# A change to a kernel

A Trainium2 kernel in Tile. Each change is traced through the code before it is run; then its result is given, and at the end why.

## The inputs

From the reference program:

~~~python
kernel_name = 'mk_xattn_ffn_d2_seqx_r8_12bbb5'
~~~

The reference program's inputs, by name, type and shape:

~~~text
x: float32 [4, 512, 128]
ctx_1024: float32 [4, 32, 128]
L0_xattn_ln_m_g: float32 [128]
L0_xattn_ln_m_b: float32 [128]
L0_xattn_ln_l_g: float32 [128]
L0_xattn_ln_l_b: float32 [128]
L0_xattn_Wq: float32 [128, 1024]
L0_xattn_Wkv: float32 [128, 2048]
L0_xattn_Wout: float32 [1024, 128]
L0_ffn_router_w: float32 [128, 8]
L0_ffn_router_b: float32 [8]
L0_ffn_w1: float32 [8, 128, 1024]
L0_ffn_w2: float32 [8, 512, 128]
L1_xattn_w_q: float32 [128, 128]
L1_xattn_w_kv: float32 [128, 16]
L1_xattn_w_concat: float32 [128, 128]
L1_ffn_Wr: float32 [128, 8]
L1_ffn_Wg: float32 [8, 128, 256]
L1_ffn_Wu: float32 [8, 128, 256]
L1_ffn_Wd: float32 [8, 256, 128]
~~~

## The kernel

This version passes the check below. Parts that the changes do not touch are left out, as marked.

~~~python
from contextlib import ExitStack
import numpy as np
import concourse.bass as bass
import concourse.tile as tile
from concourse import mybir
from concourse._compat import with_exitstack
F32 = mybir.dt.float32
F32R = mybir.dt.float32r
I32 = mybir.dt.int32
BF16 = mybir.dt.bfloat16
AF = mybir.ActivationFunctionType
ALU = mybir.AluOpType
AX = mybir.AxisListType
PSUM = bass.MemoryType.PSUM
DRAM = bass.MemoryType.DRAM
B, S, D = 4, 512, 128
H, DH = 16, 64
CK = 32
NT = S // 128
AHEAD = 6
# ... lines 21 to 41 stand in the diff
for _k, _w in (
    ("id", 128), ("one", 128),
    ("m16", 16), ("desc", 8), ("tri", 64), ("s128", 20), ("j", 128), ("tok", 24), ("slot", 40), ("sel", 128), ("u", 128), ("e0", 1), ("e64", 1),
):
    _C[_k] = slice(_n, _n + _w)
    _n += _w
C_N, C_A = _n, _C["sel"].start
def const_array():
# ... lines 50 to 52 left out
    c[:, _C["one"]] = 1.0
# ... lines 54 to 56 left out
    for h in range(4):
        c[64 + h, _C["sel"].start + h * CK : _C["sel"].start + (h + 1) * CK] = 1.0
# ... lines 59 to 66 left out
class Ordered:
    class Engine:
        def __init__(self, tc, eng):
            self.tc, self.eng, self.last = tc, eng, None
        def __getattr__(self, k):
            f = getattr(self.eng, k)
            def call(*a, **kw):
                r = f(*a, **kw)
                ins = getattr(r, "ins", None)
                if ins is not None:
                    if self.last is not None:
                        self.tc.add_manual_dep(
                            ins, self.last.name,
                            mybir.DependencyInfo(mybir.DependencyClass.NoSync, mybir.DependencyReason.DATA),
                            reason="kept in the order of calls",
                        )
                    self.last = ins
                return r
            return call
    def __init__(self, tc, nc, engines):
        self._nc = nc
        for e in engines:
            setattr(self, e, Ordered.Engine(tc, getattr(nc, e)))
    def __getattr__(self, k):
        return getattr(self._nc, k)
# ... lines 92 to 95 left out
):
    nc = tc.nc
    E = ctx.enter_context
    ET = mybir.EngineType
    pass
    one = E(tc.tile_pool(name="one", bufs=1))
    p2 = E(tc.tile_pool(name="p2", bufs=2))
    dr = E(tc.tile_pool(name="dr", bufs=1, space=DRAM))
    psS = E(tc.tile_pool(name="psS", bufs=3, space=PSUM))
    psC = E(tc.tile_pool(name="psC", bufs=2, space=PSUM))
    psV = E(tc.tile_pool(name="psV", bufs=1, space=PSUM))
    psM = E(tc.tile_pool(name="psM", bufs=2, space=PSUM))
    def bank(pool, tag):
        return pool.tile([128, 512], F32, name=f"ps{tag}", tag=tag)
    fill = [(psM, "m")]
    def fbank():
        return bank(*fill[0])
    now = [0]
    todo = {}
    def at(hs, f, *args):
        assert hs >= now[0]
        todo.setdefault(hs, []).append((lambda: f(*args)) if args else f)
    def later(k, f, *args):
        at(now[0] + k, f, *args)
    def tick():
        q = todo.get(now[0], [])
        while q:
            q.pop(0)()
        todo.pop(now[0], None)
        now[0] += 1
    def drain():
        while todo:
            tick()
# ... lines 129 to 149 left out
    def bc(ap, shape):
        return ap.to_broadcast(shape)
    def rsqrt(v, n):
        y = p2.tile([128, NT], F32, name="ln_rs", tag="ln_rs")[:, :n]
        t = p2.tile([128, NT], F32, name="ln_t", tag="ln_t")[:, :n]
        nc.vector.tensor_copy(t, v.bitcast(I32))
        nc.vector.tensor_scalar(y.bitcast(I32), t, -0.5, 1597463007.0, ALU.mult, ALU.add)
        for _ in range(3):
            nc.vector.scalar_tensor_tensor(t, y, -0.5, y, ALU.mult, ALU.mult)
            nc.vector.tensor_tensor(t, t, v, ALU.mult)
            nc.vector.scalar_tensor_tensor(y, t, 1.5, y, ALU.add, ALU.mult)
        return y
    def layer_norm(dst, src, n, twice=False):
        st = {}
        def stats():
            t = p2.tile([128, NT, 6], F32, name="ln_st", tag="ln_st")
            mv = p2.tile([128, NT, 2], F32, name="ln_mv", tag="ln_mv")
            for i in range(n):
                nc.vector.bn_stats(t[:, i, :], src[:, i, :])
            for i in range(n):
                nc.vector.bn_aggr(mv[:, i, :], t[:, i, :])
            ve = p2.tile([128, NT], F32, name="ln_ve", tag="ln_ve")
            if twice:
                nc.vector.tensor_scalar(ve[:, :n], mv[:, :n, 1], 1.0 + EPS, EPS * EPS, ALU.mult, ALU.add)
            else:
                nc.vector.tensor_scalar(ve[:, :n], mv[:, :n, 1], EPS, None, ALU.add)
            st["mv"], st["rs"] = mv, rsqrt(ve[:, :n], n)
        def apply():
            mv, rs = st["mv"], st["rs"]
            if "exp" not in mark and "coarse" in mark:
                nb = p2.tile([128, NT], F32, name="ln_nb", tag="ln_ve")
                nc.vector.scalar_tensor_tensor(nb[:, :n], mv[:, :n, 0], -1.0, rs, ALU.mult, ALU.mult)
                for i in range(n):
                    nc.scalar.activation(dst[:, i, :], src[:, i, :], AF.Identity, bias=nb[:, i : i + 1], scale=rs[:, i : i + 1])
                return
            for i in range(n):
                ins = nc.vector.tensor_scalar(
                    dst[:, i, :], src[:, i, :], mv[:, i, 0:1], rs[:, i : i + 1],
                    ALU.subtract, ALU.mult,
                )
# ... lines 190 to 195 stand in the diff
            nc.tensor.transpose(ps[:, i * 128 : (i + 1) * 128], z[:, i, :], ident)
        return ps
    xs = one.tile([128, B * NT, 128], F32, name="xs")
    cst = one.tile([128, C_A], F32, name="cst")
    def load_x(b):
        ld = nc.sync.dma_start(xs[:, b * NT : (b + 1) * NT, :], x[b].rearrange("(t p) d -> p t d", p=128))
        if b:
            held(ld, "third")
    cx = one.tile([128, NT, 128], F32, name="cx", tag="rec")[:, 0:1, :]
# ... lines 205 to 207 left out
    ident, ones = cst[:, _C["id"]], cst[:, _C["one"]]
    ones32 = ones[:, 0:32]
    gb = one.tile([128, 4], F32, name="gb")
    for i, p in enumerate((llg, llb, lmg, lmb)):
        (nc.sync if i < 2 else nc.gpsimd).dma_start(gb[:, i : i + 1], p.rearrange("(p o) -> p o", o=1))
    rws = one.tile([128, NE], F32, name="rws")
    rbs = one.tile([128, NE], F32, name="rbs")
    wrs = one.tile([128, NE], F32, name="wrs")
# ... lines 216 to 221 stand in the diff
    Wt = [(whi[:, i, :], wlo[:, i, :]) for i in range(3)]
    NS = 4
    big = one.tile([128, NS * 4096], F32R, name="big")
    stk = big.rearrange("p (s k i c) -> p s k i c", s=NS, k=4, i=2)
    RA, RB, LA, LB = ([stk[:, s, k] for s in range(NS)] for k in range(4))
    Ahi = one.tile([128, B, H, CK], F32R, name="Ahi")
    Alo = one.tile([128, B, H, CK], F32R, name="Alo")
    vcz = [one.tile([128, H, DH], F32, name=f"vcz{i}") for i in range(2)]
    vcd = dr.tile([B, CK, H, DH], F32, name="vcd")
    dens = [dr.tile([4, 512], F32, name=f"den{i}") for i in range(2)]
    with tc.tile_pool(name="raw", bufs=1) as raw:
# ... lines 233 to 239 left out
        def split_w(i, c, eng, key=None):
            ins = nc.scalar.copy(whi[:, i, c], wraw[:, i, c])
            if key:
                held(ins, key)
            sub_hi(eng, wlo[:, i, c], wraw[:, i, c], whi[:, i, c])
        lat, V, mcx = {}, {}, {}
        def prep_batch(b):
            z = one.tile([128, NT, 128], F32, name="lnz", tag="lnz")
            n1 = layer_norm(z, xs[:, b * NT : (b + 1) * NT, :], NT, True)
            st = {}
            def tr():
                st["ps"] = transposed(z)
            def ev():
                hi = p2.tile([128, 512], F32R, name="lathi", tag="lathi")
# ... lines 254 to 263 left out
        def proj_q(b, pr):
            s = (b * 8 + pr) % NS
            sl = slice(pr * 128, pr * 128 + 128)
            ra, rb_ = RA[s], RB[s]
# ... lines 268 to 315 left out
        def prep_ctx():
# ... lines 317 to 319 left out
            ch = raw.tile([128, 128], F32R, name="ch")
# ... lines 321 to 323 left out
            def tr():
# ... lines 325 to 377 left out
                def f():
                    ps = bank(psC, "c")
                    for i in range(n):
                        mm(ps[:, i * (z - a) * CK : (i + 1) * (z - a) * CK], lat[b][0][:, (t + i) * 128 : (t + i) * 128 + 128],
                           Ahi[:, b, a:z, :].rearrange("p h k -> p (h k)"))
                    nc.vector.tensor_reduce(
                        m[:, a:z, t : t + n].rearrange("p h t -> p t h"),
                        ps[:, 0 : n * (z - a) * CK].rearrange("p (t h k) -> p t h k", t=n, k=CK), AX.X, ALU.max, negate=True
                    )
# ... lines 387 to 394 left out
                def f():
                    ps = bank(psC, "c")
                    mm(ps, RA[s][:, i, t * 128 : t * 128 + 128], LA[s][:, i, :])
                    nc.vector.tensor_reduce(mc[:, i, t : t + 1], ps, AX.X, ALU.max, negate=True)
# ... lines 399 to 417 left out
        acc, osb, P4, half, psvs = {}, {}, {}, {}, {}
        def s_tile(b, pr, i, kt):
            s = (b * 8 + pr) % NS
            ps = bank(psS, "s")
            ks = slice(kt * 128, kt * 128 + 128)
# ... lines 423 to 425 left out
            P = pP.tile([128, 512], F32, name="P", tag="P")
            mark["exp"] = nc.scalar.activation(P, ps, AF.Exp, scale=DH ** -0.5)
            return P
        def ctx_tile(b, g):
# ... lines 430 to 435 left out
            P = p2.tile([128, 512], F32, name="P4", tag="P4")
# ... lines 437 to 443 left out
                a = pA.tile([128, 512], F32, name="acc", tag="acc")
# ... lines 445 to 451 left out
        def av(b, pr, kt, Ps):
# ... lines 453 to 456 left out
            for i in range(2):
                hh = (pr % 2) * 2 + i
                mm(psv[i * 64 : i * 64 + 64, :], v[:, kt, hh * 64 : hh * 64 + 64], Ps[i], kt == 0, False)
            for i in range(2):
                accum(b, pr * 2 + i, kt, Ps[i])
            if kt == 3:
                p4 = P4[(b, pr // 2)]
                mm(psv, vcz[b % 2][:, pr * 2 : pr * 2 + 2, :].rearrange("p h d -> p (h d)"), p4, False, True)
                o = pO.tile([128, 512], F32, name="osb", tag="osb")
                nc.scalar.copy(o, psv)
                osb[(b, pr)] = o
                for i in range(2):
                    h = pr * 2 + i
                    j = slice(CK * (h % 4), CK * (h % 4) + CK)
                    a = acc[(b, h)]
                    eng = nc.vector if b == B - 1 and h >= 14 else nc.gpsimd
                    eng.tensor_tensor(a[j, :], a[j, :], p4[j, :], ALU.add)
        def den(b, g, L=(3, 8, 9)):
            ps = fbank()
            for j in range(4):
                mm(ps[32 * j : 32 * j + 32, :], ones32, acc.pop((b, g * 4 + j)))
            r = one.tile([128, 512], F32, name="rec", tag="rec")
            nc.scalar.copy(r, ps)
            q = p2.tile([128, 16], F32, name="rq", tag="rq")
            for j in range(4):
                nc.sync.dma_start(
                    q[32 * j : 32 * j + 32, :], r[32 * j : 32 * j + 1, :].rearrange("o (c k) -> o c k", k=16)
                )
            R = [p2.tile([128, 512], F32, name="R", tag="R") for _ in range(2)]
            d = dens[g % 2]
            def rc():
                nc.vector.reciprocal(q, q)
                nc.sync.dma_start(d.rearrange("j (c k) -> (j c) k", k=16), q)
# ... lines 490 to 499 stand in the diff
            ps = fbank()
            for t in range(NT):
                for pp in range(2):
                    o = osb[(b, g * 2 + pp)]
                    mm(ps[:, t * 128 : t * 128 + 128], o[:, t * 128 : t * 128 + 128], wo[:, g * 2 + pp, :],
                       pp == 0, pp == 1)
            xt = xs[:, b * NT : (b + 1) * NT, :].rearrange("p t d -> p (t d)")
            later(1, lambda: nc.vector.tensor_tensor(xt, ps, xt, ALU.add))
# ... lines 508 to 523 left out
        drain()
        proj_q(0, 0)
        cfs[4]()
        sraw = one.tile([128, 512], F32, name="sraw", tag="rec")[:, 0 : C_N - C_A]
# ... lines 528 to 531 left out
        def stacks(k):
            cp = nc.scalar.copy if k else nc.vector.tensor_copy
            fs = (
# ... lines 535 to 542 left out
        fs = coarse(0, 0)
        for f in fs[:-2] + ctx_max(0, 0, 4) + fs[-2:]:
            f()
        drain()
# ... lines 547 to 563 left out
    pO = E(tc.tile_pool(name="pO", bufs=4))
    pP = E(tc.tile_pool(name="pP", bufs=10))
    pA = E(tc.tile_pool(name="pA", bufs=6))
    sm = E(tc.tile_pool(name="sm", bufs=1))
    bufs, scat = {}, {}
    bufs, scat = {}, {}
    class Route:
        def __init__(self, key, bs, w, bias, topk):
            self.key, self.bs, self.w, self.bias, self.topk = key, bs, w, bias, topk
            self.n = len(bs) * NT
            self.ntl = self.n * topk + NE - 1
            self.N = self.n * 128
            bufs[key] = (
                dr.tile([self.N, 128], F32, name=f"zd{key}"),
                dr.tile([topk * self.N + self.ntl * 128, 128], F32, name=f"yd{key}"),
# ... lines 579 to 592 stand in the diff
                ps = fbank()
                for t in range(NT):
                    mm(ps[:, t * NE : t * NE + NE], st["zT"][:, t * 128 : t * 128 + 128], self.w)
                i = self.bs.index(b) * NT
                dst = self.lg[:, i : i + NT, :]
                pl = ps[:, 0 : NT * NE].rearrange("p (t e) -> p t e", e=NE)
                if self.bias is None:
# ... lines 600 to 606 stand in the diff
            m = sm.tile([128, n, 1], F32, name="mx", tag="mx", bufs=2)
            nc.vector.tensor_reduce(m[:, :, 0], src, AX.X, ALU.max)
            q = sm.tile([128, n, NE], F32, name="q", tag="q", bufs=2)
            nc.vector.tensor_tensor(q, src, bc(m, [128, n, NE]), ALU.is_equal)
            nc.vector.tensor_tensor(q, q, desc, ALU.mult)
            k = sm.tile([128, n, 1], F32, name="k", tag="k", bufs=2)
            nc.vector.tensor_reduce(k[:, :, 0], q, AX.X, ALU.max)
            O = sm.tile([128, n, NE], F32, name="O", tag="O", bufs=2)
            nc.vector.tensor_tensor(O, q, bc(k, [128, n, NE]), ALU.is_equal)
            return m, O
        def choose(self):
            n, lg = self.n, self.lg
            m1, O1 = self.top(lg)
            self.Os = [O1]
            if self.topk == 1:
                ex = sm.tile([128, n, NE], F32, name="ex", tag="q", bufs=2)
                nc.vector.tensor_tensor(ex, lg, bc(m1, [128, n, NE]), ALU.subtract)
                nc.scalar.activation(ex, ex, AF.Exp)
                self.ex = ex
                self.Ot = sm.tile([128, n, NE], BF16, name="Ot", tag="Ot")
                nc.vector.tensor_copy(self.Ot, O1)
            else:
                l2 = sm.tile([128, n, NE], F32, name="l2", tag="l2")
                nc.vector.scalar_tensor_tensor(l2, O1, -3.0e38, lg, ALU.mult, ALU.add)
                m2, O2 = self.top(l2)
                self.Os.append(O2)
                d = sm.tile([128, n], F32, name="dl", tag="dl")
                nc.vector.tensor_tensor(d, m2[:, :, 0], m1[:, :, 0], ALU.subtract)
                nc.scalar.activation(d, d, AF.Exp)
                self.ex = d
                self.Ot = sm.tile([128, n, NE], BF16, name="Ot", tag="Ot")
                nc.vector.tensor_tensor(self.Ot, O1, O2, ALU.add)
        def counts(self):
# ... lines 640 to 642 left out
            N = n * NE
# ... lines 644 to 648 left out
        def weights(self):
# ... lines 650 to 664 left out
        def places(self):
            n, ntl, ps = self.n, self.ntl, self.ps
# ... lines 667 to 678 left out
            pr = ps[:, 0 : n * NE].rearrange("p (t e) -> p t e", e=NE)
            nc.vector.tensor_tensor(rk, pr, bc(base, [128, n, NE]), ALU.add)
            self.pos = []
            for O in self.Os:
                w = sm.tile([128, n, NE], F32, name="pw", tag="q", bufs=2)
                nc.vector.tensor_tensor(w, rk, O, ALU.mult)
                pf = sm.tile([128, n, 1], F32, name="pf", tag="pf", bufs=2)
                nc.vector.tensor_reduce(pf[:, :, 0], w, AX.X, ALU.add)
                hi = sm.tile([128, n, 1], F32, name="hi", tag="hi", bufs=2)
                nc.vector.tensor_scalar(hi, pf, 1.0 / 128, -0.498046875, ALU.mult, ALU.add)
                nc.vector.tensor_scalar(hi, hi, 12582912.0, -12582912.0, ALU.add, ALU.add)
                nc.vector.scalar_tensor_tensor(pf, hi, -128.0, pf, ALU.mult, ALU.add)
                self.pos.append((hi, pf))
            end = sm.tile([128, 1, NE], F32, name="end", tag="end")
            nc.vector.scalar_tensor_tensor(end, nt, 128.0, base, ALU.mult, ALU.add)
            te = pA.tile([128, 512], F32, name="te", tag="acc")[0:1, 0 : ntl * NE].rearrange("p (j e) -> p j e", e=NE)
            jj = cst[0:1, _C["slot"]][:, 0:ntl, None]
            nc.vector.tensor_tensor(te, bc(end[0:1], [1, ntl, NE]), bc(jj, [1, ntl, NE]), ALU.is_lt)
            tf = sm.tile([1, ntl], F32, name="tf", tag="tf")
            nc.vector.tensor_reduce(tf, te, AX.X, ALU.add)
            self.ti = one.tile([1, ntl], I32, name=f"ti{self.key}")
            nc.vector.tensor_scalar(self.ti, tf, float(NE - 1), None, ALU.min)
        def invert(self):
            n, ntl, N = self.n, self.ntl, self.N
            st = {}
            def chunk(k, c):
                hi, lo = self.pos[k]
                ts = slice(c * NT, c * NT + NT)
                if k + c == 0:
                    st["ps"] = fbank()
                T = sm.tile([128, NT, ntl], F32, name="T", tag="T", bufs=2)
# ... lines 710 to 716 stand in the diff
                       k == self.topk - 1 and c * NT + t == n - 1)
            def ids():
                v = sm.tile([128, ntl], F32, name="v", tag="iv")
                nc.vector.tensor_copy(v, st["ps"][:, 0:ntl])
                m = sm.tile([128, ntl], F32, name="m", tag="im")
                nc.vector.tensor_scalar(m, v, 0.0, None, ALU.is_equal)
                nc.vector.scalar_tensor_tensor(m, cst[:, _C["slot"]][:, 0:ntl], float(self.topk * N), m, ALU.add, ALU.mult)
                nc.vector.scalar_tensor_tensor(m, v, -1.0, m, ALU.add, ALU.add)
                self.dst = one.tile([128, ntl], I32, name=f"dst{self.key}")
                nc.vector.tensor_copy(self.dst, m)
                if self.topk == 2:
                    nc.vector.tensor_scalar(m, v, float(N), float(-N), ALU.is_gt, ALU.mult)
                    nc.vector.tensor_tensor(v, v, m, ALU.add)
                nc.vector.tensor_scalar(v, v, -1.0, 0.0, ALU.add, ALU.max)
# ... lines 731 to 741 stand in the diff
                skip_runtime_bounds_check_because="the expert number is clamped to 0..7 where it is computed",
# ... lines 743 to 749 stand in the diff
                    out=xt[j // LD][:, j % LD, :], out_offset=None, in_=zd,
                    in_offset=bass.IndirectOffsetOnAxis(ap=r.src[:, j : j + 1], axis=0),
                )
        def X(j):
            if j >= r.ntl:
                return
            ps = bank(psM, "m")
            nc.tensor.transpose(ps[:, 0:128], xt[j // LD][:, j % LD, :], ident)
            xx = p2.tile([128, 4, 128], F32R, name="xx", tag="P4")
            xh, xl = xx[:, 0], xx[:, 1]
            nc.scalar.copy(xh, ps[:, 0:128])
            sub_hi(nc.vector, xl, ps[:, 0:128], xh)
            xT[j] = (xh, xl)
        def Hs(j):
            if j >= r.ntl:
                return
            e, xx = es[j], xT.pop(j)
            h = [bank(psS, "s") for _ in range(nch // 2)]
            for c, ps in enumerate(h):
                mm3(ps, xx, (wh(e, c), wl(e, c)))
            a = h[0][:, 0:F]
            g = h[1] if nch == 4 else h[0][:, F : 2 * F]
# ... lines 772 to 778 stand in the diff
            else:
                nc.vector.scalar_tensor_tensor(th, th, 0.5, g, ALU.mult, ALU.mult)
            act[j] = th
        def T(j):
            if not 0 <= j < r.ntl:
                return
            th = act.pop(j)
            ps = bank(psM, "m")
            for c in range(nch):
                nc.tensor.transpose(ps[:, c * 128 : c * 128 + 128], th[:, c * 128 : c * 128 + 128], ident)
            aTs[j] = aT = pP.tile([128, 512], F32, name="aT", tag="P")[:, 0:F]
            nc.scalar.copy(aT, ps[:, 0:F])
        def Y(j):
            if not 0 <= j < r.ntl:
                return
            aT = aTs.pop(j)
# ... lines 795 to 801 stand in the diff
            ).ins
# ... lines 803 to 821 stand in the diff
        def load():
            for k in range(r.topk):
                yg.append(pA.tile([128, NT, 128], F32, name="yg", tag="acc"))
                ld = nc.sync.dma_start(
                    yg[k], bufs[r.key][1][k * r.N + i * 128 : k * r.N + i * 128 + 512, :].rearrange("(t p) d -> p t d", p=128)
                ).ins
                for ins in scat[r.key]:
                    tc.add_manual_dep(
                        ld, ins.name,
# ... lines 831 to 841 stand in the diff
    VW = [vcz[b // 2][:, (b % 2) * 8 : (b % 2) * 8 + 8, :].rearrange("p a c -> p (a c)") for b in range(B)]
    m16 = bc(cst[:, _C["m16"]][:, :, None], [128, H, CK])
    def prep_l1():
        st = {}
        fs = []
        def a():
            t = one.tile([128, 8, 128], F32, name="l1in", tag="wo")
# ... lines 849 to 853 left out
        def b_():
            ps = fbank()
            nc.tensor.transpose(ps[:, 0:128], st["cx"], ident)
            nc.tensor.transpose(ps[:, 128:256], st["wq"], ident)
            st["cT"] = one.tile([128, 512], F32, name="cT1", tag="rec")
            nc.scalar.copy(st["cT"][:, 0:256], ps[:, 0:256])
            wt = st["cT"][:, 256:512].rearrange("p (i h c) -> p i h c", i=2, c=8)
            for i in range(2):
                nc.vector.tensor_copy(wt[:, i], bc(st["wk"][:, None, i * 8 : i * 8 + 8], [128, 16, 8]))
        def c():
            ps = fbank()
            for i in range(2):
                mm(ps[:, i * 128 : i * 128 + 128], st["cT"][:, 256 + i * 128 : 384 + i * 128], st["cT"][:, 0:128])
            kv = one.tile([128, 512], F32, name="kv1", tag="latf")[:, 0:256]
            nc.scalar.copy(kv, ps[:, 0:256])
            st["kv"] = kv.rearrange("p (a b k) -> p a b k", a=2, b=B)
        fs += [a, None, b_, None, c, None]
        def d(b, i):
            bd = pA.tile([128, H, CK], F32, name="bd", tag="acc")
            nc.vector.tensor_tensor(bd, bc(st["kv"][:, i, b, None, :], [128, H, CK]), m16, ALU.mult)
            st[("bd", i, b)] = bd
        def e(b):
            ps = fbank()
# ... lines 877 to 879 left out
        def f(b):
            ps = fbank()
            bd = st[("bd", 1, b)]
            for j in range(4):
                mm(ps[:, j * 128 : j * 128 + 128], bd[:, j * 4 : j * 4 + 4, :].rearrange("p h k -> p (h k)"), st["wc"])
            nc.scalar.copy(VW[b], ps)
        for b in range(B):
            fs += [lambda b=b: d(b, 0), lambda b=b: d(b, 1), lambda b=b: e(b), lambda b=b: f(b)]
# ... lines 888 to 908 stand in the diff
            q["m"] = sm.tile([128, H, 1], F32, name="mx1", tag="mx1", bufs=2)
            nc.vector.tensor_reduce(q["m"][:, :, 0], s3, AX.X, ALU.max)
            q["P"] = pA.tile([128, H, CK], F32, name="P1", tag="acc")
            nc.vector.tensor_tensor(q["P"], s3, bc(q["m"], [128, H, CK]), ALU.subtract)
            nc.scalar.activation(q["P"], q["P"], AF.Exp, scale=8.0 ** -0.5)
        def su():
            d = sm.tile([128, H, 1], F32, name="sm1", tag="sm1", bufs=2)
# ... lines 916 to 922 stand in the diff
            for j in range(4):
                nc.tensor.transpose(ps[:, j * 128 : j * 128 + 128], Pf[:, j * 128 : j * 128 + 128], ident)
            q["T"] = pA.tile([128, 512], F32, name="PT", tag="acc")
            nc.scalar.copy(q["T"], ps)
        def o():
            q["o"] = fbank()
            for j in range(4):
# ... lines 930 to 936 stand in the diff
    def split_to(hi, lo, raw_, eng):
        nc.scalar.copy(hi, raw_)
        sub_hi(eng, lo, raw_, hi)
    def stage(e):
# ... lines 941 to 952 left out
    def wd_load():
        nc.scalar.dma_start(
            we["t"][:, 4096:6144].rearrange("p (e c d) -> p e c d", e=NE, c=2), Wd.rearrange("e (c p) d -> p e c d", p=128)
        )
    def gu_load():
        v = [p2.tile([128, NT, 256], F32, name=f"gu{i}", tag="V").rearrange("p a c -> p (a c)") for i in range(2)]
        v.append(one.tile([128, 8, 128], F32, name="gu2", tag="wo").rearrange("p a c -> p (a c)"))
        r = [p2.tile([128, 512], F32, name=f"gu{i}", tag="R") for i in (3, 4)]
# ... lines 961 to 971 left out
    units = [(b, g) for b in range(B) for g in range(4)]
# ... lines 973 to 979 left out
    drain()
    r0 = [Route(f"0{i}", bs, rws, rbs, 1) for i, bs in enumerate(GROUPS)]
    def run_at(h, fs, step=1):
# ... lines 983 to 986 left out
    def at_list(h, ks, fs):
        for k, f in zip(ks, fs):
            at(h + k, f)
# ... lines 990 to 1031 left out
    for u in range(len(units)):
        slot(u)
        h0 = base + u * 16
        if u == 8:
            at_list(h0, (0, 5, 6, 8), r0[0].logits(0))
        if u == 11:
            at_list(h0, (0, 5, 6, 8), r0[0].logits(1))
        if u == 12:
            route_tail(r0[0], h0 + 2, 2)
        if u == 14:
            at_list(h0 + 8, (0, 5, 6, 8), r0[1].logits(2))
# ... lines 1043 to 1052 left out
        b, g = units[u]
        for n in range(8):
            pp, kt = divmod(n, 4)
            pr = g * 2 + pp
            if n == 3:
                ctx_tile(b, g)
            Ps = [s_tile(b, pr, i, kt) for i in range(2)]
            pend.append((b, pr, kt, Ps))
            tick()
            if len(pend) > 1:
                av(*pend.pop(0))
            tick()
    while pend:
# ... lines 1066 to 1131 stand in the diff
    "L0_ffn_w2", "L1_xattn_w_q", "L1_xattn_w_kv", "L1_xattn_w_concat", "L1_ffn_Wr", "L1_ffn_Wg",
    "L1_ffn_Wu", "L1_ffn_Wd",
]
def kernel(**inputs):
    import concourse.bacc as _bacc
# ... lines 1137 to 1139 left out
    for name in _INS:
        a = np.ascontiguousarray(inputs[name])
        arrays[f"in_{name}_dram"] = a
        args.append(nc.dram_tensor(f"in_{name}_dram", a.shape, mybir.dt.from_np(a.dtype), kind="ExternalInput").ap())
    c = const_array()
    arrays["in_const_dram"] = c
    args.append(nc.dram_tensor("in_const_dram", c.shape, F32, kind="ExternalInput").ap())
    args.append(nc.dram_tensor("out_0_dram", (B, S, D), F32, kind="ExternalOutput").ap())
# ... lines 1148 to 1151 left out
~~~

## The check

Each version is built for the chip and then run in the instruction-level simulator with its race detector on. The run must end, and the outputs must be finite and agree with the reference within bounds. A version can fail by a data race, a semaphore race, a deadlock, NaN or inf, wrong values, a read of memory that it has not written, or a refusal by the build. The simulator fills memory that was never written with NaN and refuses most reads of bytes that still belong to an earlier tile. Tile gives a tile its slot at its first write; tiles of one tag take their slots in the order in which the code first writes them, while other ready work may be reordered; a deadlock over slots is found when the kernel is built. The race detector takes semaphore waits and drains, with what follows from them, as order. Queue order serves between TensorE's matmuls and transposes, except in the row-tile case below; on another engine it does not order a compute instruction's write after an earlier compute instruction's read, whatever the distance. It also counts as data races, when nothing orders them, two engines on one PSUM bank and 32-partition quadrant, reads included; two matmuls from different row tiles of one tiling mode into one bank and quadrant; and two Pool instructions in which different Q7 cores both read or both write the same 16 partitions, the cores being counted from each operand's start partition. A wait on an engine's compute instruction covers its earlier compute instructions. Most reads of SBUF or PSUM bytes last written under another tensor's name are refused, padding included.

## Change 1, to the kernel above

~~~diff
--- before.py
+++ after.py
@@ -21,21 +21,11 @@
 NE = 8
 EPS = 1e-5
 GROUPS = ((0, 1), (2, 3))
-SCHED = dict(
-    ord=("vector", "tensor", "gpsimd", "scalar"),
-    out14=3, out15=10, wd=14, lg3=(12, 13, 14, 15), rB=(16, 17, 18, 19, 21, 22, 24),
-    l1=[12, 13, 14] + [16 + i for i in range(16)], gu=33, p0=False, p1=False,
-    f0A=[2 * i for i in range(17)],
-    sA=dict(
-        load=(0, 0), add=(4, 5), prep=((5, 6, 7), (9, 10, 12)),
-        tile=((8, 10, 12, 14), (16, 18, 20, 22)), lg=((22, 23, 24, 25), (30, 31, 32, 33)), route=(34, 35, 36, 37, 39, 40, 41, 42, 43)),
-    f0B=[0, 2, 4, 6, 9, 13, 17, 21, 25, 29, 31, 33, 35, 37, 39, 41, 43],
-    sB=dict(
-        load=(0, 0), add=(4, 5), prep=((5, 6, 7), (9, 10, 12)),
-        tile=((8, 10, 12, 14), (16, 18, 20, 22)), lg=((22, 23, 24, 25), (30, 31, 32, 33)), route=(34, 35, 36, 37, 39, 40, 41, 42, 43)),
-    f1A=[0, 1, 2, 3, 4, 5, 6, 9, 12, 15, 18, 21, 24, 27, 29, 31, 33, 34, 35, 36, 37, 39, 41, 43, 44],
-    finA=((3, 6), (8, 10)),
-    f1B=list(range(40)),
+PAT = (
+    [2] * 4 + [3] * 20,
+    [0, 0, 0, 4, 4, 4, 5, 6, 6, 6, 6, 6, 6, 6, 6, 6, 6],
+    [0, 0, 0, 0, 0, 4] + [4] * 30,
+    [0] * 8 + [1] * 20,
 )
 _C = {}
 _n = 0
@@ -190,6 +180,30 @@
                 if i == 0:
                     pin(ins)
         return stats, apply
+    def norm_by_tile(alloc, src):
+        t = p2.tile([128, NT, 6], F32, name="ln_st", tag="ln_st")
+        mv = p2.tile([128, NT, 2], F32, name="ln_mv", tag="ln_mv")
+        st = {}
+        def stat(i):
+            nc.vector.bn_stats(t[:, i, :], src[:, i, :])
+        def dev():
+            for i in range(NT):
+                nc.vector.bn_aggr(mv[:, i, :], t[:, i, :])
+            st["rs"] = p2.tile([128, NT], F32, name="ln_rs", tag="ln_rs")
+            ve = p2.tile([128, NT], F32, name="ln_ve", tag="ln_ve")
+            nc.vector.tensor_scalar(ve, mv[:, :, 1], EPS, None, ALU.add)
+            nc.gpsimd.tensor_tensor(st["rs"], ve, nhalf, ALU.pow)
+        def apply():
+            rs = st["rs"]
+            dst = alloc()
+            nb = p2.tile([128, NT], F32, name="ln_nb", tag="ln_t")
+            nc.vector.scalar_tensor_tensor(nb, mv[:, :, 0], -1.0, rs, ALU.mult, ALU.mult)
+            for i in range(NT):
+                if i % 2:
+                    nc.scalar.activation(dst[:, i, :], src[:, i, :], AF.Identity, bias=nb[:, i : i + 1], scale=rs[:, i : i + 1])
+                else:
+                    nc.vector.tensor_scalar(dst[:, i, :], src[:, i, :], mv[:, i, 0:1], rs[:, i : i + 1], ALU.subtract, ALU.mult)
+        return stat, dev, apply
     def transposed(z):
         ps = fbank()
         for i in range(NT):
@@ -216,6 +230,8 @@
     wo = one.tile([128, 8, 128], F32, name="wo", tag="wo")
     selm = one.tile([128, 128], F32R, name="selm")
     before, every = one.tile([128, 128], BF16, name="before"), one.tile([128, 128], BF16, name="every")
+    nhalf = one.tile([128, NT], F32, name="nhalf")
+    nc.gpsimd.memset(nhalf, -0.5)
     wp = one.tile([128, 6144], F32R, name="wp", tag="wp")
     whi = wp[:, 0:3072].rearrange("p (i c) -> p i c", i=3)
     wlo = wp[:, 3072:6144].rearrange("p (i c) -> p i c", i=3)
@@ -490,10 +506,13 @@
                 for pp in range(2):
                     for i in range(2):
                         nc.sync.dma_start(R[pp][i * 64 : i * 64 + 64, :], d[pp * 2 + i].partition_broadcast(64))
-            later(L[0], rc)
+            if L:
+                later(L[0], rc)
             def mul(pp):
                 o = osb[(b, g * 2 + pp)]
                 nc.vector.tensor_tensor(o, o, R[pp], ALU.mult)
+            if not L:
+                return [lambda: None, rc, lambda: mul(0), lambda: mul(1)]
             later(L[1], mul, 0)
             later(L[2], mul, 1)
         def outproj(b, g):
@@ -579,14 +598,21 @@
             )
             scat[key] = []
             self.lg = sm.tile([128, self.n, NE], F32, name=f"lg{key}", tag="lg", bufs=2)
-        def logits(self, b):
-            z = one.tile([128, NT, 128], F32, name="zr", tag="lnz")
-            s, a = layer_norm(z, xs[:, b * NT : (b + 1) * NT, :], NT)
+        def logits(self, b, late=False):
             st = {}
+            def z():
+                st["n"] = one.tile([128, NT, 128], F32, name="zr", tag="lnz")
+                return st["n"]
+            src = xs[:, b * NT : (b + 1) * NT, :]
+            s, a = None, None
+            if late:
+                stat, s, a = norm_by_tile(z, src)
+            else:
+                s, a = layer_norm(z(), src, NT)
             def tr():
                 i = self.bs.index(b) * 512
-                nc.sync.dma_start(bufs[self.key][0][i : i + 512, :].rearrange("(t p) d -> p t d", p=128), z)
-                ps = transposed(z)
+                nc.sync.dma_start(bufs[self.key][0][i : i + 512, :].rearrange("(t p) d -> p t d", p=128), st["n"])
+                ps = transposed(st["n"])
                 st["zT"] = pA.tile([128, 512], F32, name="zT", tag="acc")
                 nc.scalar.copy(st["zT"], ps)
             def lg():
@@ -600,7 +626,7 @@
                     nc.vector.tensor_copy(dst, pl)
                 else:
                     nc.vector.tensor_tensor(dst, pl, bc(self.bias[:, None, :], [128, NT, NE]), ALU.add)
-            return [s, a, tr, lg]
+            return ([stat] if late else []) + [s, a, tr, lg]
         def top(self, src):
             n = self.n
             desc = bc(cst[:, None, _C["desc"]], [128, n, NE])
@@ -710,7 +736,7 @@
                 nc.vector.tensor_tensor(T, bc(hi[:, ts], [128, NT, ntl]), bc(cst[:, None, _C["j"]][:, :, 0:ntl], [128, NT, ntl]), ALU.is_equal)
                 tok = cst[:, _C["tok"]][:, k * n + c * NT : k * n + c * NT + NT, None]
                 nc.vector.tensor_tensor(T, T, bc(tok, [128, NT, ntl]), ALU.mult)
-                Q = sm.tile([128, NT, 128], F32, name="Q", tag="Q")
+                Q = pA.tile([128, NT, 128], F32, name="Q", tag="acc")
                 nc.vector.tensor_tensor(Q, bc(lo[:, ts], [128, NT, 128]), bc(cst[:, None, _C["j"]], [128, NT, 128]), ALU.is_equal)
                 for t in range(NT):
                     mm(st["ps"][:, 0:ntl], Q[:, t, :], T[:, t, :], k + c + t == 0,
@@ -731,11 +757,11 @@
                 self.src = one.tile([128, ntl], I32, name=f"src{self.key}")
                 nc.vector.tensor_copy(self.src, v)
             return [lambda k=k, c=c: chunk(k, c) for k in range(self.topk) for c in range(len(self.bs))] + [ids]
-    def ffn(r, wh, wl, wd, nch, pool=False):
+    def ffn(r, wh, wl, wd, nch, pool=lambda j: False, ahead=()):
         zd, yd = bufs[r.key]
         LD = 4
         F = nch * 128
-        es, xt, xT, act, aTs = [], {}, {}, {}, {}
+        es, xt, xT, act, aTs, done = [], {}, {}, {}, {}, set()
         def regs():
             _, v = nc.values_load_multi_w_load_instructions(
                 r.ti[0:1, :], engines=[mybir.EngineType.PE], min_val=0, max_val=NE - 1,
@@ -743,7 +769,8 @@
             )
             es.extend(v)
         def load(j):
-            if j < r.ntl:
+            if j < r.ntl and j not in done and hasattr(r, "src"):
+                done.add(j)
                 if j % LD == 0:
                     xt[j // LD] = pP.tile([128, LD, 128], F32, name="xt", tag="P")
                 nc.gpsimd.indirect_dma_start(
@@ -772,7 +799,7 @@
             th = pP.tile([128, 512], F32, name="th", tag="P")[:, 0:F]
             nc.scalar.activation(th, a, AF.Tanh, scale=0.5)
             nc.vector.scalar_tensor_tensor(th, th, 1.0, a, ALU.add, ALU.mult)
-            if pool:
+            if pool(j):
                 gs = pP.tile([128, 512], F32, name="gs", tag="P")[:, 0:F]
                 nc.scalar.activation(gs, g, AF.Copy, scale=0.5)
                 nc.gpsimd.tensor_tensor(th, th, gs, ALU.mult)
@@ -795,7 +822,7 @@
             py = bank(psV, "v")
             for c in range(nch):
                 mm(py[:, 0:128], aT[:, c * 128 : c * 128 + 128], wd(es[j], c), c == 0, c == nch - 1)
-            y = pO.tile([128, 512], F32, name="y", tag="osb")[:, 0:128]
+            y = sm.tile([128, 128], F32, name="y", tag="y", bufs=4)
             nc.scalar.copy(y, py[:, 0:128])
             ins = nc.gpsimd.indirect_dma_start(
                 out=yd, out_offset=bass.IndirectOffsetOnAxis(ap=r.dst[:, j : j + 1], axis=0), in_=y, in_offset=None,
@@ -803,19 +830,21 @@
             tc.declare_no_dep(ins, group=r.key, reason="every slot has a row of its own")
             tc.add_to_no_dep_group(r.key, ins)
             scat[r.key].append(ins)
+        def begin():
+            for j in range(AHEAD):
+                load(j)
+            regs()
+            X(0)
+            X(1)
         def step(j):
-            if j == 0:
-                for i in range(AHEAD):
-                    load(i)
-                regs()
-                X(0)
-                X(1)
-            load(j + AHEAD)
-            Hs(j)
-            T(j - 1)
-            X(j + 2)
-            Y(j - 2)
-        return [lambda j=j: step(j) for j in range(r.ntl + 2)]
+            def h():
+                if j + AHEAD < r.ntl:
+                    load(j + AHEAD)
+                elif ahead and 0 <= j + AHEAD - r.ntl < AHEAD:
+                    ahead[0](j + AHEAD - r.ntl)
+                Hs(j)
+            return [h, lambda: T(j - 1), lambda: X(j + 2), lambda: Y(j - 2)]
+        return load, begin, [step(j) for j in range(r.ntl + 2)]
     def combine(r, b):
         i = r.bs.index(b) * NT
         yg = []
@@ -831,11 +860,10 @@
                         mybir.DependencyInfo(mybir.DependencyClass.Sync, mybir.DependencyReason.DATA),
                         reason="a token's rows may come from any of the scatters",
                     )
-        def add():
-            for t in range(NT):
-                xt = xs[:, b * NT + t, :]
-                for y, w in zip(yg, r.wts):
-                    nc.vector.scalar_tensor_tensor(xt, y[:, t, :], w[:, i + t : i + t + 1], xt, ALU.mult, ALU.add)
+        def add(t):
+            xt = xs[:, b * NT + t, :]
+            for y, w in zip(yg, r.wts):
+                nc.vector.scalar_tensor_tensor(xt, y[:, t, :], w[:, i + t : i + t + 1], xt, ALU.mult, ALU.add)
         return [load, add]
     Mh = Ahi.rearrange("p b h k -> p b (h k)")
     Ml = Alo.rearrange("p b h k -> p b (h k)")
@@ -888,21 +916,23 @@
         return fs
     def attn1_prep(b):
         st = {}
-        z = pA.tile([128, NT, 128], F32, name="z1", tag="acc")
-        s, a = layer_norm(z, xs[:, b * NT : (b + 1) * NT, :], NT)
+        def z():
+            st["n"] = pA.tile([128, NT, 128], F32, name="z1", tag="acc")
+            return st["n"]
+        stat, s, a = norm_by_tile(z, xs[:, b * NT : (b + 1) * NT, :])
         def tr():
-            st["ps"] = transposed(z)
+            st["ps"] = transposed(st["n"])
             zh = p2.tile([128, 512], F32R, name="zh", tag="lathi")
             nc.scalar.copy(zh, st["ps"])
             zl = p2.tile([128, 512], F32R, name="zl", tag="latlo")
             sub_hi(nc.vector, zl, st["ps"], zh)
             st["z"] = (zh, zl)
-        return st, [s, a, tr, None]
-    def attn1_tile(st, b, t):
+        return st, [stat, s, a, tr]
+    def attn1_tile(st, b, t, pool):
         ts = slice(t * 128, t * 128 + 128)
         q = {}
         def s():
-            q["s"] = fbank()
+            q["s"] = bank(psS, "s")
             mm3(q["s"], (st["z"][0][:, ts], st["z"][1][:, ts]), (Mh[:, b], Ml[:, b]))
         def mx():
             s3 = q["s"].rearrange("p (h k) -> p h k", k=CK)
@@ -916,7 +946,7 @@
             nc.vector.tensor_reduce(d[:, :, 0], q["P"], AX.X, ALU.add)
             rc = sm.tile([128, H, 1], F32, name="rc1", tag="rc1", bufs=2)
             nc.vector.reciprocal(rc, d)
-            nc.vector.tensor_tensor(q["P"], q["P"], bc(rc, [128, H, CK]), ALU.mult)
+            (nc.gpsimd if pool else nc.vector).tensor_tensor(q["P"], q["P"], bc(rc, [128, H, CK]), ALU.mult)
         def tr():
             ps = fbank()
             Pf = q["P"].rearrange("p h k -> p (h k)")
@@ -930,7 +960,7 @@
                 mm(q["o"][:, 0:128], q["T"][:, j * 128 : j * 128 + 128], VW[b][:, j * 128 : j * 128 + 128], j == 0, j == 3)
             xt = xs[:, b * NT + t, :]
             nc.vector.tensor_tensor(xt, q["o"][:, 0:128], xt, ALU.add)
-        return [(0, s), (1, mx), (3, su), (5, tr), (6, o)]
+        return [s, mx, su, tr, o]
     we = {}
     def space():
         we["t"] = one.tile([128, 6144], F32, name="we", tag="wp")
@@ -1066,66 +1096,123 @@
         av(*pend.pop(0))
     fill[0] = (psC, "c")
     mark.pop("exp")
-    def steps(h, fs, ks):
-        for f, k in zip(fs, ks):
-            at(h + k, f)
-        return h + ks[len(fs) - 1] + 1
-    def second(i, h, k):
+    drain()
+    nc = Ordered(tc, nc, ("tensor", "vector", "scalar", "gpsimd"))
+    def weave(steps, chain, pat):
+        chain = list(chain)
+        for j, fs in enumerate(steps):
+            n = pat[j] if j < len(pat) else 0
+            for i, f in enumerate(fs):
+                f()
+                for _ in range((i + 1) * n // len(fs) - i * n // len(fs)):
+                    if chain:
+                        g = chain.pop(0)
+                        if g:
+                            g()
+        for g in chain:
+            if g:
+                g()
+    def par(*fs):
+        return lambda: [f() for f in fs]
+    def second(i, pool):
         r = Route(f"1{i}", GROUPS[i], wrs, None, 2)
-        for n, b in enumerate(r.bs):
-            cm = combine(r0[i], b)
-            at(h + k["load"][n], cm[0])
-            at(h + k["add"][n], cm[1])
-            st, fs = attn1_prep(b)
-            at_list(h, k["prep"][n], fs)
+        cm = {b: combine(r0[i], b) for b in r.bs}
+        pr = {}
+        lg = {}
+        tiles = []
+        pre = {}
+        for b in r.bs:
+            st, (stat, dev, app, tr) = attn1_prep(b)
+            load, add = cm[b]
+            pre[b] = [lambda t=t, add=add, stat=stat: (add(t), stat(t)) for t in range(NT)] + [dev, app, tr]
             for t in range(NT):
-                for o, f in attn1_tile(st, b, t):
-                    at(h + k["tile"][n][t] + o, f)
-            at_list(h, k["lg"][n], r.logits(b))
-        at_list(h, k["route"], [r.choose, r.counts, r.weights, r.places] + r.invert())
-        return r
-    def finish(r, h, ks):
-        for b, (k0, k1) in zip(r.bs, ks):
-            cm = combine(r, b)
-            at(h + k0, cm[0])
-            at(h + k1, cm[1])
-            at(h + k1 + 1, lambda b=b: nc.sync.dma_start(
-                out[b].rearrange("(t p) d -> p t d", p=128), xs[:, b * NT : (b + 1) * NT, :]))
+                tiles.append((b, t, attn1_tile(st, b, t, pool)))
+        a, z = r.bs
+        out_ = [cm[b][0] for b in r.bs], pre[a]
+        ch = []
+        n = len(tiles)
+        pb = list(pre[z])
+        post = []
+        for k in range(n + 3):
+            if k < n:
+                s, mx = tiles[k][2][0:2]
+                ch.append(par(s, mx))
+            if 0 <= k - 1 < n:
+                ch.append(tiles[k - 1][2][2])
+            if 0 <= k - 2 < n:
+                ch.append(tiles[k - 2][2][3])
+            if 0 <= k - 3 < n:
+                b, t, q = tiles[k - 3]
+                if b not in lg:
+                    lg[b] = r.logits(b, True)
+                ch.append(lambda q=q, t=t, stat=lg[b][0]: (q[4](), stat(t)))
+                if t == NT - 1 and b == a:
+                    post = lg[b][1:]
+            for _ in range(2):
+                if pb:
+                    ch.append(pb.pop(0))
+            if post:
+                ch.append(post.pop(0))
+        ch += post + lg[z][1:]
+        rt = [r.choose, r.counts, r.weights, r.places] + r.invert()
+        return r, out_[0], out_[1], ch, rt
     W0 = (wcol(2048, 0), wcol(2048, 1024), wdn(512, 0), 4)
     W1 = (wcol(1024, 0), wcol(1024, 512), wdn(256, 4096), 2)
-    K = SCHED
-    h = now[0]
-    nc = Ordered(tc, nc, K["ord"])
-    den(*units[15])
+    def now_(f, *a):
+        f(*a)
+        drain()
     for e in range(4, 8):
         w1_split(e, nc.vector)
         if e % 2:
             w2_load(e - 1)
-    at(h + K["out14"], outproj, *units[14])
-    at(h + K["out15"], outproj, *units[15])
-    at(h + K["wd"], wd_load)
-    at_list(h, K["lg3"], r0[1].logits(3))
-    at_list(h, K["rB"], [r0[1].choose, r0[1].counts, r0[1].weights, r0[1].places] + r0[1].invert())
-    at_list(h, K["l1"], [f for f in prep_l1() if f])
-    at(h + K["gu"], gu_load)
-    h1 = steps(h, ffn(r0[0], *W0, pool=K["p0"]), K["f0A"])
-    while now[0] < h1:
-        tick()
-    ra = second(0, h1, K["sA"])
-    h2 = steps(h1, ffn(r0[1], *W0, pool=K["p1"]), K["f0B"])
-    while now[0] < h2:
-        tick()
+    wd_load()
+    ld_b, begin_b, st_b = None, None, None
+    fB = {}
+    load, begin, st = ffn(r0[0], *W0, ahead=(lambda j: fB["f"][0](j),))
+    dn = den(*units[15], L=None)
+    chain = [dn[0], None, None, dn[1], None, None, None, dn[2], dn[3], lambda: now_(outproj, *units[14]), lambda: now_(outproj, *units[15])]
+    lg = r0[1].logits(3, True)
+    chain += [lambda: [lg[0](t) for t in range(NT)]] + lg[1:]
+    chain += [r0[1].choose, r0[1].counts, r0[1].weights, r0[1].places] + r0[1].invert()
+    fB["f"] = ffn(r0[1], *W0, pool=lambda j: True)
+    l1 = [f for f in prep_l1() if f]
+    chain += l1 + [gu_load]
+    begin()
+    weave(st, chain, PAT[0])
+    load, begin, st = fB["f"]
+    ra, lds, pre, ch, rt = second(0, True)
+    for f in lds:
+        f()
+    begin()
+    weave(st, pre + ch + rt, PAT[1])
     for e in range(NE):
         gu_split(e)
-    rb_ = second(1, h2, K["sB"])
-    h3 = steps(h2, ffn(ra, *W1), K["f1A"])
-    while now[0] < h3:
-        tick()
-    finish(ra, h3, K["finA"])
-    steps(h3, ffn(rb_, *W1), K["f1B"])
-    drain()
-    finish(rb_, now[0], ((0, 1), (0, 1)))
-    drain()
+    rb_, lds, pre, ch, rt = second(1, True)
+    for f in lds:
+        f()
+    fb = ffn(ra, *W1)
+    fb[1]()
+    weave(fb[2], pre + ch + rt, PAT[2])
+    fc = ffn(rb_, *W1)
+    fc[1]()
+    fin = []
+    for b in ra.bs:
+        cm = combine(ra, b)
+        fin.append((cm, b))
+    for cm, b in fin:
+        cm[0]()
+    def store(b):
+        nc.sync.dma_start(out[b].rearrange("(t p) d -> p t d", p=128), xs[:, b * NT : (b + 1) * NT, :])
+    ch = []
+    for cm, b in fin:
+        ch += [lambda cm=cm, t=t: cm[1](t) for t in range(NT)] + [lambda b=b: store(b)]
+    weave(fc[2], ch, PAT[3])
+    for b in rb_.bs:
+        cm = combine(rb_, b)
+        cm[0]()
+        for t in range(NT):
+            cm[1](t)
+        store(b)
 _INS = [
     "x", "ctx_1024", "L0_xattn_ln_m_g", "L0_xattn_ln_m_b", "L0_xattn_ln_l_g", "L0_xattn_ln_l_b",
     "L0_xattn_Wq", "L0_xattn_Wkv", "L0_xattn_Wout", "L0_ffn_router_w", "L0_ffn_router_b", "L0_ffn_w1",
~~~

### Trace

1. Hunks, in order.
- `SCHED` becomes `PAT`, four lists of counts.
- `norm_by_tile` is new: p2 tags `ln_st`, `ln_mv`, `ln_rs`, `ln_ve`, `ln_t`, and a Pool `pow`.
- `nhalf` [128,4] and a Pool memset are new.
- `den` gains a form with `L=None` that returns callables.
- `logits` gains `late`, with `zr` allocated in a callback.
- `Q` moves from sm to pA tag `acc`.
- `ffn` gains `pool(j)`, `ahead`, a `done` set, `begin`, and four-part steps.
- `y` moves from pO `osb` to sm `y`, 4 slots.
- `add` works per tile `t`.
- `attn1_prep` allocates late. `attn1_tile` takes its scores from psS and may multiply on Pool.
- The tail replaces ticks by `weave`.

2. `norm_by_tile`. Who writes the operands of `nc.gpsimd.tensor_tensor(st["rs"], ve, nhalf, ALU.pow)`? `ve` is written whole by the line before, from `mv[:, :, 1]`, after four `bn_aggr`. `nhalf` is written whole by `nc.gpsimd.memset(nhalf, -0.5)` under that name. All operands are SBUF, fp32 and [128,4], so the Pool ban on PSUM is not touched. Variance plus 1e-5 is positive, so the power is finite and equals the reciprocal root. The Trainium skill does not say whether Pool takes `pow` in a tensor_tensor; this stays a residual risk. `apply` computes either rs*x - mean*rs or (x-mean)*rs, which are the same value. The ScalarE form with [128,1] bias and scale is also used in `layer_norm`.

3. Space. `Q` leaves sm: 512*4 = 2048 bytes. `y` enters: 4 slots of 128*4 = 2048 bytes. `nhalf` adds 16 bytes before padding. Net growth is one padding unit. The hidden tiles prevent a full total, but the growth is small.

4. Start of the tail. `drain()` runs all pending work, so unit 14's multiplications are done if its den was queued by the left-out loop lines. The `w1_split` and `w2_load` calls now come before `den(*units[15], L=None)`. At that point `acc` holds four tiles of unit 15. Does `stage` need more than two `acc` slots? Its lines are left out, so nothing can be concluded from them. `den` then pops the four `acc` tiles and copies the bank to `rec`. It returns `[noop, rc, mul0, mul1]`, and `mul` is defined before that return. `rc` writes `R` at chain index 3 and the muls read it at indices 7 and 8. `outproj` of 14 and 15 follows at 9 and 10, each drained at once, so the `later(1, ...)` addition also runs. The four `osb` tiles live until then, while FFN steps are already running. Could `y` compete for those slots? No: `y` now has sm tag `y`.

5. `ahead`. Route 00 has n=8, ntl=8+7=15, so 17 steps. Step j issues `ahead[0](j-9)` for j=9..14. `load` skips silently when `src` is missing; if load(0) were skipped and load(1) ran, `xt[0]` would be absent. Chain count: 11 for den/outproj, 1 stat item, 4 more logits items (16), four route items (20), two chunks and `ids` (23). Weave trips: steps 0..3 run 2 each, giving 8; steps 4..8 run 3 each, giving 11, 14, 17, 20, 23. `ids`, the 23rd item, therefore runs within step 8, and step 9's `h` is first to test `hasattr(r, "src")`. It is exactly in time, with no margin but fixed in code order. Loads 0..5 follow, and `begin` of the second FFN skips them through `done`.

6. The rest of that chain is 19 callables of `prep_l1` plus `gu_load`, 43 in all; the pattern offers 8+13*3=47. `l1in` and `gu2` share tag `wo`: outproj reads `wo` before `l1in`, and the last `f(b)` reads `wc` before `gu_load`. `cT1` takes `rec` after den's DMA reads. `gu3` and `gu4` take `R` after the muls. Each needed release precedes the allocation in code order, which matters because four engines are kept in call order.

7. Slots of tag `P`, 10. At step 9 the live tiles are xt group 2, group 3, the new group 0, up to two `th` and two `aT`: 7. In the second FFN `pool` adds `gs`, so about 3 xt + 2 `th` + 2 `aT` + 1 `gs` = 8. This fits. `gs` is written by ScalarE from PSUM before Pool reads it from SBUF, and the factor 0.5 matches the other branch. `xx` has two P4 slots: `begin` fills 0 and 1, and X(j+2) comes after Hs(j). It fits.

8. `second(0)`, building `ch`, n=8 tiles. `pre[a]` is 4 add/stat items, dev, app, tr. `pb` has 7 items, two per k: k=0 and 1 add/stat, k=2 dev and app, k=3 tr. Tile (z,0) issues its scores at k=4, so `st["z"]` exists. `zh`/`zl` have two slots, enough for a and z.

9. `acc` slots, 6. `lds` puts two `yg` there. `yg` of a ends before z1(a); `yg` of z ends at k=1. At k=2: P1_1, P1_2, PT_0, z1(z), with P1_0 just leaving, so 5. At k=3: PT_1 is written beside P1_2, P1_3, PT_0, z1(z), with P1_1 leaving after its transposes: 6 at most. At k=8 `zT` joins only P7, PT_5 and PT_6. `te` and `Q` come in the route tail, when tiles are finished. In the last phase four `yg` of ra sit beside an FFN that uses no `acc`. No allocation waits for a later release.

10. LN temporaries, two slots each. pre(z) reads `mv` in app at k=2; logits(a) stats run at k=3..6, dev k=6, apply k=7, tr k=8, lg k=9; logits(z) stats run at k=7..10. At most two `ln_st` or `ln_mv` are live. The `lnz` tile of a is read at k=8, and z's apply comes after k=10. Does each stat see the final xs tile? The lambda runs `q[4]()`, which adds attention output to tile t, then `stat(t)`. It does. The lambdas bind `q`, `t` and `stat` as defaults, so late binding is no fault.

11. PSUM. Hs takes at most two psS banks and consumes them within itself; `par(s, mx)` takes one and finishes reading it in `mx`. With 3 slots this closes. psC holds the counts bank until `places`, then invert's bank across chunks; the other fbank users of a chain come earlier and are read at once. X and T use psM. Two live tiles never share a bank; a reader on another engine waits by Tile's semaphore.

12. Combination. `combine` loads are created after each `weave` has run every Y, so `scat[key]` is complete and the Sync dependency covers every scatter. Group ra's adds finish before `store(b)` reads xs, and rb's likewise. `gu_split` overwrites layer-0 weights after the second FFN's steps are written, so Tile orders those writes behind the reads. Registers are loaded in each `begin`, once per FFN, as before.

13. Weighing. The riskiest new access is the early gather for route 01; the count 23 at the end of step 8 closes it. Tightest slots are `acc` at k=3, which fit six. Residual risks are Pool `pow` and the unseen staging lines. No fault follows from the printed code, so the forecast is that it passes.

Verdict before the run: it passes the check (chance of passing: 77 in 100).

### Result

The version passed the check.

## Why change 1 passed

A near version deadlocked:

~~~text
DeadlockException: Deadlock detected!
Tile l1in_5884 (needed by I-5885, InstDMACopy from kernel.py::878) is waiting for a slot of tag 'wo' of pool 'one' (bufs=1); all of that tag's slots are held by wo_89.
Tile y_5485 (needed by I-5486, InstTensorCopy from kernel.py::64) is waiting for a slot of tag 'osb' of pool 'pO' (bufs=4); all of that tag's slots are held by osb_5017, osb_5138, osb_5242, osb_5307.
Tile R_5334 (needed by I-5448, InstDMACopy from kernel.py::508) is waiting for a slot of tag 'R' (without tag= or offset=, a tile's tag is its name) of pool 'p2' (bufs=2); all of that tag's slots are held by R_5235, R_5236.
[cut]
~~~

From that version to this one:

~~~diff
--- before.py
+++ after.py
@@ -737,5 +737,5 @@
                 tok = cst[:, _C["tok"]][:, k * n + c * NT : k * n + c * NT + NT, None]
                 nc.vector.tensor_tensor(T, T, bc(tok, [128, NT, ntl]), ALU.mult)
-                Q = sm.tile([128, NT, 128], F32, name="Q", tag="Q")
+                Q = pA.tile([128, NT, 128], F32, name="Q", tag="acc")
                 nc.vector.tensor_tensor(Q, bc(lo[:, ts], [128, NT, 128]), bc(cst[:, None, _C["j"]], [128, NT, 128]), ALU.is_equal)
                 for t in range(NT):
@@ -823,5 +823,5 @@
             for c in range(nch):
                 mm(py[:, 0:128], aT[:, c * 128 : c * 128 + 128], wd(es[j], c), c == 0, c == nch - 1)
-            y = pO.tile([128, 512], F32, name="y", tag="osb")[:, 0:128]
+            y = sm.tile([128, 128], F32, name="y", tag="y", bufs=4)
             nc.scalar.copy(y, py[:, 0:128])
             ins = nc.gpsimd.indirect_dma_start(
@@ -1097,4 +1097,5 @@
     fill[0] = (psC, "c")
     mark.pop("exp")
+    drain()
     nc = Ordered(tc, nc, ("tensor", "vector", "scalar", "gpsimd"))
     def weave(steps, chain, pat):
~~~

The riskiest place is the tail, where the callables returned by `den(*units[15], L=None)` and both `outproj` calls sit inside the FFN weave while `Ordered` keeps four engines in call order. With `PAT[0]` starting `[2] * 4`, five chain items (indices 0 to 4) precede `Y(0)` in step 2; the `outproj` calls are indices 9 and 10, reached in step 4. Until then units 14 and 15 hold four `osb` tiles.

The near version took `y` from that four-slot tag, and its message shows `y_5485` waiting on four held `osb` tiles. The scalar copy into `y` precedes the `outproj` work that would free them. `y = sm.tile(..., tag="y", bufs=4)` removes that wait.

The message also has `R_5334` waiting on `R_5235` and `R_5236`, likely unit 14's pair. Without `drain()` before `Ordered`, unit 14's pending `mul` calls would run only at the drain inside `now_(outproj, ...)`, behind unit 15's `mul` calls, which need the new `R`. The added `drain()` issues them first. `l1in_5884` waiting on `wo_89` is likely downstream, since `outproj` reads `wo`.

The old schedule placed `outproj` of unit 14 at tick 3, before `Y(0)` at tick 4, with `y` still in `osb`. The rule comes from the message and code: a slot's release must not lie behind its waiter in kept order. The diff also has a third edit, which moves `Q` from sm to pA tag `acc`; it frees 2048 bytes per partition in sm, what the four `y` slots take, and answers no wait that the message shows. No run separates the three edits.

The trace in hindsight. Step 4 decided it: it found four live `osb` tiles across running FFN steps, closed that with the `y` tag, and credited `drain()` with unit 14's multiplications. It did not count the two `R` slots there; step 6 only places later users after the muls.

Step 11 is false: "the other fbank users of a chain come earlier". In the first chain `chain += l1 + [gu_load]` follows `invert()`, and ten of the 19 `prep_l1` callables (`b_`, `c`, four `e`, four `f`) call `fbank()` later. This is harmless.

The pass settles Pool `pow` for this build and simulator, and the slots of the left-out staging lines. Step 4's "if its den was queued" and its `stage` doubt rested on left-out lines. The chip is not run.

To carry over. When work that frees a pool slot is moved into a chain woven with other steps under fixed per-engine order, count the chain items issued before each new user of that tag, and check that callbacks still pending from the old scheduler are issued first.
